# A change to a kernel

A Trainium2 kernel in raw Bass. Each change is traced through the code before it is run; then its result is given, and at the end why.

## The inputs

From the reference program:

~~~python
kernel_name = 'mk_sandwich_d1_jaxref_r8_7fdab2'
_drawn_inputs = setup_inputs
def setup_inputs(seed: int=0):
    np.random.seed(seed)
    _w = jnp.asarray
    def _L0_attn_setup():
        import jax, jax.numpy as jnp
        import numpy as np
        B, T, C, R = (8, 128, 128, 64)
        EPS = 1e-05
        key = jax.random.key(seed)
        ks = jax.random.split(key, 8)
        x = jax.random.normal(ks[0], (B, T, C), dtype=jnp.float32)
        W_attn = jax.random.normal(ks[1], (3 * C, C), dtype=jnp.float32) * 0.02
        W_proj = jax.random.normal(ks[2], (C, C), dtype=jnp.float32) * 0.02
        lora_attn_A = jax.random.normal(ks[3], (C, R), dtype=jnp.float32) * 0.02
        lora_attn_B = jax.random.normal(ks[4], (R, 3 * C), dtype=jnp.float32) * 0.02
        lora_proj_A = jax.random.normal(ks[5], (C, R), dtype=jnp.float32) * 0.02
        lora_proj_B = jax.random.normal(ks[6], (R, C), dtype=jnp.float32) * 0.02
        bn_gamma = jnp.ones((3 * C,), dtype=jnp.float32)
        bn_beta = jnp.zeros((3 * C,), dtype=jnp.float32)
        return {'x': x, 'W_attn': W_attn, 'W_proj': W_proj, 'lora_attn_A': lora_attn_A, 'lora_attn_B': lora_attn_B, 'lora_proj_A': lora_proj_A, 'lora_proj_B': lora_proj_B, 'bn_gamma': bn_gamma, 'bn_beta': bn_beta}
    _L0_attn_in = _L0_attn_setup()
    def _L0_ffn_setup():
        import jax, jax.numpy as jnp
        import numpy as np
        E = 16
        F_C = 2.0
        D = 128
        I = 4 * D
        IS = 2 * D
        B, S = (4, 128)
        key = jax.random.key(seed)
        ks = jax.random.split(key, 8)
        w = 0.02
        return {'hidden_states': jax.random.normal(ks[0], (B, S, D), dtype=jnp.float32), 'gate_w': jax.random.normal(ks[1], (E, D), dtype=jnp.float32) * w, 'Wg': jax.random.normal(ks[2], (E, I, D), dtype=jnp.float32) * w, 'Wu': jax.random.normal(ks[3], (E, I, D), dtype=jnp.float32) * w, 'Wd': jax.random.normal(ks[4], (E, D, I), dtype=jnp.float32) * w, 'Sg': jax.random.normal(ks[5], (IS, D), dtype=jnp.float32) * w, 'Su': jax.random.normal(ks[6], (IS, D), dtype=jnp.float32) * w, 'Sd': jax.random.normal(ks[7], (D, IS), dtype=jnp.float32) * w}
    _L0_ffn_in = _L0_ffn_setup()
    _d = {'L0_attn_x': _L0_attn_in['x'], 'L0_attn_W_attn': _L0_attn_in['W_attn'], 'L0_attn_W_proj': _L0_attn_in['W_proj'], 'L0_attn_lora_attn_A': _L0_attn_in['lora_attn_A'], 'L0_attn_lora_attn_B': _L0_attn_in['lora_attn_B'], 'L0_attn_lora_proj_A': _L0_attn_in['lora_proj_A'], 'L0_attn_lora_proj_B': _L0_attn_in['lora_proj_B'], 'L0_attn_bn_gamma': _L0_attn_in['bn_gamma'], 'L0_attn_bn_beta': _L0_attn_in['bn_beta'], 'L0_ffn_gate_w': _L0_ffn_in['gate_w'], 'L0_ffn_Wg': _L0_ffn_in['Wg'], 'L0_ffn_Wu': _L0_ffn_in['Wu'], 'L0_ffn_Wd': _L0_ffn_in['Wd'], 'L0_ffn_Sg': _L0_ffn_in['Sg'], 'L0_ffn_Su': _L0_ffn_in['Su'], 'L0_ffn_Sd': _L0_ffn_in['Sd']}
    _x0 = _d['L0_attn_x']
    _d['L0_attn_x'] = jax.random.normal(jax.random.fold_in(jax.random.key(seed), 1), (16, 256, 128), dtype=_x0.dtype)
    del _x0
    return _d
def setup_inputs(seed=0):
    import zlib
    import numpy as np
    out = dict(_drawn_inputs(seed))
    spreads = {'L0_attn_bn_gamma': (1.0, 0.2), 'L0_attn_bn_beta': (0.0, 0.1)}
    factors = {}
    for name, (base, spread) in spreads.items():
        noise = np.random.default_rng([zlib.crc32(name.encode()), seed]).standard_normal(out[name].shape)
        drawn = base * np.exp(spread * noise) if base else spread * noise
        out[name] = jnp.asarray(drawn.astype(out[name].dtype))
    for name, factor in factors.items():
        out[name] = (out[name] * factor).astype(out[name].dtype)
    return out
~~~

## The kernel

This version passes the check below. Parts that the changes do not touch are left out, as marked.

~~~python
from contextlib import ExitStack
import concourse.bass as bass
from concourse import mybir
F32 = mybir.dt.float32
BF16 = mybir.dt.bfloat16
F16 = mybir.dt.float16
I32 = mybir.dt.int32
ALU = mybir.AluOpType
ACT = mybir.ActivationFunctionType
AX = mybir.AxisListType.X
P = 128
EPS = 1e-5
MASKED = -1.0e30
ds = bass.ds
def pipeline(eng, body, steps, lo, hi, turn=2):
    for n in range(lo):
        body(n // turn, n % turn)
    with eng.Fori(lo // turn, hi // turn) as h:
        for k in range(turn):
            body(h, k)
    for n in range(hi, steps):
        body(n // turn, n % turn)
def stage(h, k, behind, count, turn=2):
    n = turn * h + k - behind
    if isinstance(n, int) and not 0 <= n < count:
        return None
    return n, h + (k - behind) // turn, (k - behind) % turn
def need(eng, semaphore, value):
    if not isinstance(value, int) or value > 0:
        eng.wait_ge(semaphore, value)
def build(nc, x, low_rank_in, attn_w_in, ffn_w_in, w_experts, out):
    TOK = x.shape[0]
    D = x.shape[1]
    NT = TOK // P
    B = TOK // 256
    R = low_rank_in.shape[0]
    E = w_experts.shape[0]
    CAP = TOK * 2 // E
    NS = CAP // P
    IC = w_experts.shape[2] // (3 * P)
    GU = 2 * IC * P
    SC = (ffn_w_in.shape[1] - E) // (3 * P)
    NG = TOK // 512
    NCH = TOK // P
    ROW = D + E
    DIGITS = 15
    FOUR_BIT = 21
    LEFT = (2 * DIGITS - 2 - FOUR_BIT) // 2 + 1
    SCALE = float(D) ** -0.5
    W_UP = 64.0
    assert D == P and CAP == 512 and E * 8 == P and NCH * E == 512 and NG * 2 == DIGITS + 1
    table = nc.dram_tensor("token_table", [TOK, ROW], F32, kind="Internal").ap()
    acc = nc.dram_tensor("ffn_sum", [TOK, D], F32, kind="Internal").ap()
    with ExitStack() as ctx:
        def sb(name, shape, dt=F32):
            return ctx.enter_context(nc.sbuf_tensor(name, shape, dt))
        def sem(name):
            return ctx.enter_context(nc.semaphore(name))
        bank = [ctx.enter_context(nc.psum_tensor(f"bank{i}", [P, 512], F32)) for i in range(8)]
# ... lines 60 to 65 left out
        before = sb("before", [P, P], F16)
# ... lines 67 to 134 left out
        rinv = sb("rinv", [P, NT])
        score = sb("score", [P, NT, E])
        by_expert = sb("by_expert", [P, 512])
        hits = sb("hits", [P, 3, 512], BF16)
        cand = sb("cand", [P, 2, 3], I32)
        cand_next = sb("cand_next", [P, 3], I32)
        enough = sb("enough", [P, 7])
# ... lines 142 to 161 left out
        idx_in = sb("idx_in", [P, 4, NS], I32)
        idx_out = sb("idx_out", [P, 4, NS], I32)
# ... lines 164 to 168 left out
        w_gu_hi = sb("w_gu_hi", [P, 2, GU], F16)
        w_gu_lo = sb("w_gu_lo", [P, 2, GU], F16)
        w_down = sb("w_down", [P, 2, IC * P])
        xg = sb("xg", [P, 2, NS, ROW])
        weight = sb("weight", [P, 4, NS])
        xgT_hi = sb("xgT_hi", [P, 2, CAP], F16)
        xgT_lo = sb("xgT_lo", [P, 2, CAP], F16)
        gelu = sb("gelu", [P, 2, CAP])
        hid = sb("hid", [P, 2, IC, CAP])
        eo = sb("eo", [P, 2, NS, D])
        attn_loaded = sem("attn_loaded")
        ffn_loaded = sem("ffn_loaded")
# ... lines 181 to 232 left out
        counted = sem("counted")
        counts_summed = sem("counts_summed")
        search_step = sem("search_step")
        sh_gate_done = sem("sh_gate_done")
        sh_up_done = sem("sh_up_done")
        sh_gelu = sem("sh_gelu")
        sh_up = sem("sh_up")
# ... lines 240 to 247 left out
        down_loaded = [sem(f"down_loaded{i}") for i in range(2)]
# ... lines 249 to 257 left out
        kept = sem("kept")
        gate_done = sem("gate_done")
        up_done = sem("up_done")
        gelu_done = sem("gelu_done")
        hid_done = sem("hid_done")
        eo_done = sem("eo_done")
        tail_done = sem("tail_done")
        tail_scaled = sem("tail_scaled")
        eo_scaled = sem("eo_scaled")
        scattered = [sem(f"scattered{i}") for i in range(2)]
# ... lines 268 to 276 left out
        PER_MAX, PER_IDX = 3, 4
        A_STEPS, A_LO, A_HI = B + 6, 8, B - 2
        E_TURN, E_LO, E_HI = 4, 4, E - 4
# ... lines 280 to 286 left out
        def _(sp):
# ... lines 288 to 295 left out
            def load_now(n, k):
                need(sp, vals_done, n - 1)
                sp.dma_start(xT_now[:, k, :], xT[:, ds(256 * n, 256)]).then_inc(xT_now_loaded[k], 16)
            def body(h, k):
                if s := stage(h, k, -1, B):
                    load_now(s[0], s[2])
                if s := stage(h, k, 4, B):
                    n, _, kk = s
                    sp.wait_ge(xr_ready, n + 1)
                    sp.dma_start(table_v[:, ds(2 * n, 2), 0:D], xr[:, kk, :, :]).then_inc(xr_stored[kk], 16)
                if s := stage(h, k, 5, B):
                    n, _, kk = s
                    sp.wait_ge(xrT_ready, n + 1)
                    sp.dma_start(xT[:, ds(256 * n, 256)], xrT[:, kk, :]).then_inc(xrT_kept[kk], 16)
# ... lines 310 to 317 left out
            with sp.Fori(0, NG // 2) as h:
                for k in range(2):
                    g = 2 * h + k
                    sp.wait_ge(sh_out_copied, g + 1)
                    sp.dma_start(acc_v[:, ds(4 * g, 4), :], sout[:, k, :, :]).then_inc(sh_stored[k], 16)
            def load_gate_up(e, k):
                sp.wait_ge(gu_hi_ready, e - 1)
                sp.wait_ge(gu_lo_ready, e - 1)
                sp.dma_start(w_gu[:, k, :], w_experts[ds(e, 1), :, 0:GU].rearrange("a p n -> p (a n)")
                             ).then_inc(gu_loaded[k], 16)
            def load_down(e, k):
                sp.wait_ge(eo_done, e - 1)
                sp.dma_start(w_down[:, k, :], w_experts[ds(e, 1), :, GU:].rearrange("a p n -> p (a n)")
                             ).then_inc(down_loaded[k], 16)
            load_gate_up(2, 0)
            with sp.Fori(1, E // 2 - 1) as h:
# ... lines 334 to 339 left out
            for k in range(2):
                sp.wait_ge(scattered[k], 16 * NS * (E // 2))
            for g in range(NG):
                if g >= 4:
# ... lines 344 to 351 left out
        def _(pool):
            done = [0]
            def step(ins):
                done[0] += 1
                ins.then_inc(consts_step, 1)
                pool.wait_ge(consts_step, done[0])
            def diagonal(tile, value, base, fill_where=ALU.not_equal):
                return nc.gpsimd.affine_select(out=tile, in_=tile, compare_op=fill_where, fill=value, base=base,
                                               pattern=[[-1, tile.shape[-1]]], channel_multiplier=1)
# ... lines 361 to 370 left out
            def first(h, k):
                if s := stage(h, k, 0, NG):
                    g = s[0]
                    pool.wait_ge(ln1_var, g + 1)
                    need(pool, ln1_done_act, 2 * (g - 1))
                    nc.gpsimd.tensor_tensor(rstd[:, k, :], veps[:, k, :], neg_half[:, :],
                                            ALU.pow).then_inc(ln1_rstd, 1)
# ... lines 378 to 405 left out
            def body(h, k):
                if s := stage(h, k, 2, B + 2):
                    n, _, kk = s
                    pool.wait_ge(norm_var, n + 1)
                    need(pool, xr_ready, n - 2)
                    nc.gpsimd.tensor_tensor(rstd2[:, kk, :], veps2[:, kk, :], neg_half[:, :],
                                            ALU.pow).then_inc(norm_pow, 1)
            pipeline(pool, body, A_STEPS, A_LO, A_HI)
            with pool.Fori(0, NG // 2) as h:
                for k in range(2):
                    g = 2 * h + k
                    for c in range(SC):
                        pool.wait_ge(sh_gelu, SC * g + c + 1)
                        pool.wait_ge(sh_up, SC * g + c + 1)
                        nc.gpsimd.tensor_tensor(shid[:, k, c, :], sgelu[:, c, :], sup[:, c, :],
                                                ALU.mult).then_inc(sh_hid, 1)
            def gather(s):
                n, _, k4 = s
                k = k4 % 2
                pool.wait_ge(score_stored, 16)
                pool.wait_ge(idx_step, PER_IDX * (n + 1))
                need(pool, xg_turned, n - 1)
                need(pool, kept, n - 1)
                pool.sem_inc(pool_waited, 1)
                for t in range(NS):
                    nc.gpsimd.indirect_dma_start(
                        out=xg[:, k, t, :], out_offset=None, in_=table[:, :],
                        in_offset=bass.IndirectOffsetOnAxis(ap=idx_in[:, k4, t:t + 1], axis=0)).then_inc(gathered[k], 16)
            def scatter(s):
                n, h, k4 = s
                k, pair = k4 % 2, 2 * h + k4 // 2
                for g in range(2):
                    pool.wait_ge(sh_stored[g], 16 * (NG // 2))
                tail = isinstance(n, int) and n == E - 1
                if not tail:
                    pool.wait_ge(eo_scaled, 2 * (n + 1))
                if k == 0:
                    need(pool, scattered[1], 16 * NS * pair)
                else:
                    pool.wait_ge(scattered[0], 16 * NS * (pair + 1))
                pool.sem_inc(pool_waited, 1)
                for t in range(NS):
                    if tail:
                        pool.wait_ge(tail_scaled, t + 2)
                    nc.gpsimd.indirect_dma_start(
                        out=acc[:, :], out_offset=bass.IndirectOffsetOnAxis(ap=idx_out[:, k4, t:t + 1], axis=0),
                        in_=eo[:, k, t, :], in_offset=None, compute_op=ALU.add).then_inc(scattered[k], 16)
            def experts(h, k):
                if s := stage(h, k, -2, E, E_TURN):
                    gather(s)
                if s := stage(h, k, 1, E, E_TURN):
                    scatter(s)
            for b in range(2):
                pool.wait_ge(xr_stored[b], 16 * (B // 2))
            gather((0, 0, 0))
            gather((1, 0, 1))
            pipeline(pool, experts, E + 1, E_LO, E_HI, E_TURN)
            def last(h, k):
                if s := stage(h, k, 0, NG):
                    g, _, kk = s
                    pool.wait_ge(fin_var, g + 1)
                    need(pool, fin_normed, 4 * (g - 1))
                    nc.gpsimd.tensor_tensor(rstd[:, kk, :], veps[:, kk, :], neg_half[:, :],
# ... lines 469 to 477 left out
        def _(pe):
# ... lines 479 to 593 left out
            def turn_queries(n):
                need(pe, z_copied, n)
                nc.tensor.matmul(bank[0][:, 0:256], mix[:, :], xT[:, ds(256 * n, 256)],
                                 start=True, stop=True).then_inc(z_done, 1)
# ... lines 598 to 609 left out
            def shared(h, k):
                s0, s1 = stage(h, k, 0, NG), stage(h, k, 1, NG)
                def out_half(a):
                    if s1:
                        g, _, kk = s1
                        if a == 0:
                            pe.wait_ge(sh_hid, SC * (g + 1))
                            need(pe, sh_out_copied, g)
                        for j in range(2 * a, 2 * a + 2):
                            for c in range(SC):
                                last = nc.tensor.matmul(bank[5][:, j * D:(j + 1) * D],
                                                        shid[:, kk, c, j * P:(j + 1) * P], sd[:, c, :],
                                                        start=c == 0, stop=c == SC - 1)
                        if a == 1:
                            last.then_inc(sh_out_done, 1)
                def sum_counts(c):
                    if s0 and not (isinstance(s0[0], int) and SC * s0[0] + c >= DIGITS):
                        pe.wait_ge(counted, SC * s0[0] + c + 1)
                        nc.tensor.matmul(bank[6][:, 0:7], same_expert[:, :], count[:, :],
                                         start=True, stop=True).then_inc(counts_summed, 1)
                for c in range(SC):
                    if s0 and isinstance(s0[0], int) and SC * s0[0] + c == DIGITS:
                        pe.wait_ge(rank_dve, 1)
                        nc.tensor.transpose(bank[0][:, 0:E], least_wide[0:E, :], ident[0:E, 0:E]).then_inc(rank_pe, 1)
                    if s0:
                        g = s0[0]
                        cols = ds(512 * g, 512)
                        need(pe, sh_gelu, SC * (g - 1) + c + 1)
                        nc.tensor.matmul(bank[1 + c][:, :], sg[:, c * P:(c + 1) * P], xT[:, cols],
                                         start=True, stop=True).then_inc(sh_gate_done, 1)
                        need(pe, sh_up, SC * (g - 1) + c + 1)
                        nc.tensor.matmul(bank[3 + c][:, :], su[:, c * P:(c + 1) * P], xT[:, cols],
                                         start=True, stop=True).then_inc(sh_up_done, 1)
                    sum_counts(c)
                    out_half(c)
# ... lines 645 to 661 left out
            def look_up(s):
                n, _, k = s
                pe.wait_ge(started_ready, n + 1)
                need(pe, idx_step, PER_IDX * n)
                for t in range(NS):
                    last = nc.tensor.matmul(bank[0][:, t * 33:t * 33 + 33], started[:, k % 2, t * P:(t + 1) * P],
                                            rank_steps[:, ds(n, 1), :].rearrange("p a j -> p (a j)"),
                                            start=True, stop=True)
                last.then_inc(looked_up, 1)
            def turn_tokens(s):
                n, h, k = s
                pe.wait_ge(gathered[k % 2], 16 * NS * (2 * h + k // 2 + 1))
                need(pe, xgT_lo_ready, n)
                for t in range(NS):
                    last = nc.tensor.transpose(bank[1][:, t * P:(t + 1) * P], xg[:, k % 2, t, 0:D], ident[:, :])
                last.then_inc(xg_turned, 1)
            def product(dst, k, c):
                cols = slice(c * P, (c + 1) * P)
                nc.tensor.matmul(dst, w_gu_hi[:, k, cols], xgT_hi[:, k, :], start=True, stop=False)
                nc.tensor.matmul(dst, w_gu_hi[:, k, cols], xgT_lo[:, k, :], start=False, stop=False)
                return nc.tensor.matmul(dst, w_gu_lo[:, k, cols], xgT_hi[:, k, :], start=False, stop=True)
            def gate_up(s, c):
                n, _, k = s
                if c == 0:
                    pe.wait_ge(gu_lo_ready, n + 1)
                    pe.wait_ge(gu_hi_ready, n + 1)
                    pe.wait_ge(xgT_hi_ready, n + 1)
                    pe.wait_ge(xgT_lo_ready, n + 1)
                need(pe, gelu_done, IC * n + c - 1)
                product(bank[2 + c % 2][:, :], k % 2, c).then_inc(gate_done, 1)
                need(pe, hid_done, IC * n + c - 1)
                product(bank[4 + c % 2][:, :], k % 2, IC + c).then_inc(up_done, 1)
            def down(s):
                n, h, k4 = s
                k = k4 % 2
                pe.wait_ge(down_loaded[k], 16 * (2 * h + k4 // 2 + 1))
                pe.wait_ge(hid_done, IC * (n + 1))
                need(pe, eo_scaled, 2 * (n - 1))
                for t in range(NS):
                    tail = isinstance(n, int) and n == E - 1
                    made = bank[2 + t][:, 0:D] if tail else bank[6 + k][:, t * D:(t + 1) * D]
                    for c in range(IC):
                        last = nc.tensor.matmul(made, hid[:, k, c, t * P:(t + 1) * P],
                                                w_down[:, k, c * P:(c + 1) * P], start=c == 0, stop=c == IC - 1)
                    if tail:
                        last.then_inc(tail_done, 1)
                if not tail:
                    last.then_inc(eo_done, 1)
            def experts(h, k):
                this = stage(h, k, 0, E, E_TURN)
                if this:
                    gate_up(this, 0)
                if s := stage(h, k, 1, E, E_TURN):
                    down(s)
                if this:
                    gate_up(this, 1)
                if s := stage(h, k, -1, E, E_TURN):
                    turn_tokens(s)
                if this:
                    gate_up(this, 2)
                if s := stage(h, k, -3, E, E_TURN):
                    look_up(s)
                if this:
                    gate_up(this, 3)
# ... lines 726 to 732 left out
        def _(act):
# ... lines 734 to 807 left out
            def copy_queries(n, k):
                act.wait_ge(z_done, n + 1)
                need(act, scores_done, n - 1)
                nc.scalar.activation(zT[:, k, :], bank[0][:, 0:256], ACT.Identity,
                                     bias=mix_bias[:, 0:1]).then_inc(z_copied, 1)
# ... lines 813 to 819 left out
            def shared(h, k):
                if s := stage(h, k, 0, NG):
                    g = s[0]
                    for c in range(SC):
                        act.wait_ge(sh_gate_done, SC * g + c + 1)
                        need(act, sh_hid, SC * (g - 1) + c + 1)
                        nc.scalar.activation(sgelu[:, c, :], bank[1 + c][:, :], ACT.Gelu).then_inc(sh_gelu, 1)
                        act.wait_ge(sh_up_done, SC * g + c + 1)
                        nc.scalar.activation(sup[:, c, :], bank[3 + c][:, :], ACT.Copy).then_inc(sh_up, 1)
                if s := stage(h, k, 1, NG):
                    g, hh, kk = s
                    act.wait_ge(sh_out_done, g + 1)
                    need(act, sh_stored[kk], 16 * hh)
                    nc.scalar.activation(sout[:, kk, :, :], bank[5][:, :].rearrange("p (j d) -> p j d", d=D),
                                         ACT.Copy).then_inc(sh_out_copied, 1)
            pipeline(act, shared, NG, 4, NG)
            def weights_hi(s):
                n, h, k4 = s
                k = k4 % 2
                act.wait_ge(gu_loaded[k], 16 * (2 * h + k4 // 2 + 1))
                need(act, up_done, IC * (n - 1))
                nc.scalar.activation(w_gu_hi[:, k, :], w_gu[:, k, :], ACT.Copy, scale=W_UP).then_inc(gu_hi_ready, 1)
            def tokens_hi(s):
                n, _, k = s
                act.wait_ge(xg_turned, n + 1)
                need(act, up_done, IC * (n - 1))
                nc.scalar.activation(xgT_hi[:, k % 2, :], bank[1][:, :], ACT.Copy).then_inc(xgT_hi_ready, 1)
            def experts(h, k):
                this, following = stage(h, k, 0, E, E_TURN), stage(h, k, -1, E, E_TURN)
                def gelus(c):
                    n = this[0]
                    act.wait_ge(gate_done, IC * n + c + 1)
                    need(act, hid_done, IC * n + c - 1)
                    nc.scalar.activation(gelu[:, c % 2, :], bank[2 + c % 2][:, :], ACT.Gelu,
                                         scale=1.0 / W_UP).then_inc(gelu_done, 1)
                gelus(0)
                if following:
                    weights_hi(following)
                gelus(1)
                if following:
                    tokens_hi(following)
                gelus(2)
                gelus(3)
            weights_hi((0, 0, 0))
            act.wait_ge(rank_pe, 3)
            nc.scalar.activation(rank_steps[:, :, 0:32], bank[0][:, :].rearrange("p (e j) -> p e j", j=32),
                                 ACT.Copy).then_inc(rank_act, 1)
            shared(NG // 2, 0)
            tokens_hi((0, 0, 0))
            pipeline(act, experts, E, E_LO, E_HI, E_TURN)
            def last_norm(h, k):
                g, _, kk = stage(h, k, 0, NG)
                act.wait_ge(fin_shift, g + 1)
                for i in range(4):
                    v = acc_sb[:, ds(4 * g + i, 1), :].rearrange("p a d -> p (a d)")
                    nc.scalar.activation(v, v, ACT.Identity, bias=shiftm[:, kk, i:i + 1],
                                         scale=rstd[:, kk, i:i + 1]).then_inc(fin_normed, 1)
            pipeline(act, last_norm, NG, 2, NG)
        @block.vector
        def _(dve):
# ... lines 880 to 882 left out
            def stats(h, j, k):
                g = 4 * h + j
                dve.wait_ge(x_loaded[j], 16 * (h + 1))
                for i in range(4):
                    nc.vector.bn_stats(stat[:, k, i, :],
                                       x_sb[:, ds(4 * g + i, 1), :].rearrange("p a d -> p (a d)")).then_inc(ln1_step, 1)
                dve.wait_ge(ln1_step, 2 + LN1 * g + 4)
                dve.sem_inc(dve_waited, 1)
                for i in range(4):
                    nc.vector.bn_aggr(mv[:, k, i, :], stat[:, k, i, :]).then_inc(ln1_step, 1)
                dve.wait_ge(ln1_step, 2 + LN1 * (g + 1))
                nc.vector.tensor_scalar(veps[:, k, :], mv[:, k, :, 1], EPS, None, ALU.add).then_inc(ln1_var, 1)
            def norm(g, k):
                dve.wait_ge(ln1_rstd, g + 1)
                need(dve, ln1_done_act, 2 * (g - 1))
                nc.vector.scalar_tensor_tensor(out=shiftm[:, k, :], in0=mv[:, k, :, 0], scalar=-1.0, in1=rstd[:, k, :],
                                               op0=ALU.mult, op1=ALU.mult).then_inc(ln1_shift, 1)
                need(dve, ln1_used, g - 1)
                for i in range(2):
                    nc.vector.tensor_scalar(xn[:, k, i, 0:D],
                                            x_sb[:, ds(4 * g + i, 1), :].rearrange("p a d -> p (a d)"),
                                            mv[:, k, i, 0:1], rstd[:, k, i:i + 1], ALU.subtract,
                                            ALU.mult).then_inc(ln1_done, 1)
# ... lines 906 to 1023 left out
            dve.wait_ge(consts_ready, 2)
            nc.vector.tensor_scalar(digit_clamped[:, :, :], digit_shift[:, :, :], 0.0, None, ALU.max).then_inc(search_step, 1)
            dve.wait_ge(search_step, 1)
            nc.vector.tensor_tensor(digit_bits[:, :, :], digits[:, :, :], digit_clamped[:, :, :],
                                    ALU.logical_shift_left).then_inc(search_step, 1)
            dve.wait_ge(search_step, 2)
            nc.vector.memset(digit_bits[:, DIGITS:, :], 0).then_inc(search_step, 1)
            nc.vector.tensor_copy(cand[:, 0, :], digit_bits[:, 0, :]).then_inc(search_step, 1)
            nc.vector.memset(count[:, 3:7], float(CAP)).then_inc(search_step, 1)
            for side, digits_there, op in ((0, slice(0, LEFT), ALU.logical_shift_left),
                                           (1, slice(LEFT, DIGITS), ALU.logical_shift_right)):
                nc.vector.tensor_tensor(four_bits[:, digits_there, :], four[:, digits_there, :].bitcast(I32),
                                        place_shift[:, side, digits_there, :], op).then_inc(search_step, 1)
            dve.wait_ge(search_step, 3)
            nc.vector.tensor_tensor(digit_flip[:, :, :], digit_bits[:, 0:DIGITS, :], digit_bits[:, 1:, :],
                                    ALU.bitwise_xor).then_inc(search_step, 1)
            dve.wait_ge(search_step, 8)
            nc.vector.tensor_tensor(digit_flip[:, :, :], digit_flip[:, :, :], four_bits[:, :, :],
                                    ALU.bitwise_xor).then_inc(search_step, 1)
            dve.wait_ge(by_expert_ready, 1)
            FIRST, PER = 9, 3
            def search(i, k, side):
                dve.wait_ge(search_step, FIRST + PER * i)
                for j in range(3):
                    last = nc.vector.tensor_scalar(hits[:, j, :], by_expert[:, :], cand[:, k, j:j + 1].bitcast(F32), None,
                                                   ALU.is_ge, ALU.add, accum_out=count[:, j:j + 1])
                last.then_inc(counted, 1)
                nc.vector.tensor_tensor(cand_next[:, :], cand[:, k, :],
                                        digit_flip[:, ds(i, 1), :].rearrange("p a j -> p (a j)"),
                                        ALU.bitwise_xor).then_inc(search_step, 1)
                dve.wait_ge(counts_summed, i + 1)
                nc.vector.tensor_scalar(enough[:, :], bank[6][:, 0:7], float(CAP), None,
                                        ALU.is_ge, ALU.add, accum_out=four_plus_digit[:, :]).then_inc(search_step, 1)
                dve.wait_ge(search_step, FIRST + PER * i + 2)
                nc.vector.scalar_tensor_tensor(out=cand[:, 1 - k, :], in0=four_plus_digit[:, :].bitcast(I32).to_broadcast([P, 3]),
                                               scalar=place_shift[:, side, ds(i, 1), 0], in1=cand_next[:, :],
                                               op0=(ALU.logical_shift_left, ALU.logical_shift_right)[side],
                                               op1=ALU.bitwise_xor).then_inc(search_step, 1)
            for i in range(LEFT):
                search(i, i % 2, 0)
            with dve.Fori(LEFT // 2, DIGITS // 2) as h:
                for k in range(2):
                    search(2 * h + k, k, 1)
            search(DIGITS - 1, 0, 1)
            dve.wait_ge(search_step, FIRST + PER * DIGITS)
            def ranks():
                nc.vector.tensor_copy(least_wide[0:E, :],
                                      cand[0:E, 1, 0:1].bitcast(F32).to_broadcast([E, P])).then_inc(rank_dve, 1)
                dve.wait_ge(rank_pe, 1)
                nc.vector.tensor_copy(least[:, :], bank[0][:, 0:E]).then_inc(rank_dve, 1)
# ... lines 1074 to 1079 left out
                def flat(a):
                    return a[:, :, :].rearrange("p e j -> p (e j)")
# ... lines 1082 to 1102 left out
            def start_slots(s):
                n, _, k = s
                need(dve, looked_up, n - 1)
                nc.vector.tensor_scalar(started[:, k % 2, :], slot_row[:, :], first_rank[:, ds(n, 1)], None,
                                        ALU.is_ge).then_inc(started_ready, 1)
            def index(s):
                n, h, k4 = s
                dve.wait_ge(looked_up, n + 1)
                lk = bank[0][:, 0:NS * 33].rearrange("p (t j) -> p t j", j=33)
                nc.vector.tensor_tensor(passed[:, :, :], lk[:, :, 0:32], slot_col[:, :, :], ALU.is_le).then_inc(idx_step, 1)
                dve.wait_ge(idx_step, PER_IDX * n + 1)
                nc.vector.tensor_reduce(passed_sum[:, :], passed[:, :, :], AX, ALU.add).then_inc(idx_step, 1)
                dve.wait_ge(idx_step, PER_IDX * n + 2)
                nc.vector.scalar_tensor_tensor(out=idx_f[:, :], in0=lk[:, :, 32], scalar=32.0, in1=passed_sum[:, :],
                                               op0=ALU.mult, op1=ALU.add).then_inc(idx_step, 1)
                dve.wait_ge(idx_step, PER_IDX * n + 3)
                nc.vector.tensor_scalar(idx_in[:, k4, :], idx_f[:, :], -32.0, None, ALU.add).then_inc(idx_step, 1)
            def keep_scores(s):
                n, h, k4 = s
                dve.wait_ge(gathered[k4 % 2], 16 * NS * (2 * h + k4 // 2 + 1))
                need(dve, eo_scaled, 2 * (n - 3))
                nc.vector.tensor_scalar(weight[:, k4, :].unsqueeze(2), xg[:, k4 % 2, :, ds(D + n, 1)], 1.0 / W_UP, None,
                                        ALU.mult).then_inc(kept, 1)
            def weights_lo(s):
                n, _, k4 = s
                k = k4 % 2
                dve.wait_ge(gu_hi_ready, n + 1)
                need(dve, up_done, IC * (n - 1))
                nc.vector.scalar_tensor_tensor(out=w_gu_lo[:, k, :], in0=w_gu[:, k, :], scalar=W_UP,
                                               in1=w_gu_hi[:, k, :], op0=ALU.mult,
                                               op1=ALU.subtract).then_inc(gu_lo_ready, 1)
            def tokens_lo(s):
                n, _, k4 = s
                k = k4 % 2
                dve.wait_ge(xgT_hi_ready, n + 1)
                need(dve, up_done, IC * (n - 1))
                nc.vector.tensor_tensor(xgT_lo[:, k, :], bank[1][:, :], xgT_hi[:, k, :],
                                        ALU.subtract).then_inc(xgT_lo_ready, 1)
            def scale_out(s):
                n, h, k4 = s
                k = k4 % 2
                if isinstance(n, int) and n == E - 1:
                    dve.wait_ge(scattered[k], 16 * NS * (E // 2 - 1))
                    nc.vector.tensor_copy(idx_out[:, k4, :], idx_in[:, k4, :]).then_inc(tail_scaled, 1)
                    for t in range(NS):
                        dve.wait_ge(tail_done, t + 1)
                        dve.wait_ge(kept, E)
                        nc.vector.tensor_scalar(eo[:, k, t, :], bank[2 + t][:, 0:D],
                                                weight[:, k4, t:t + 1], None, ALU.mult).then_inc(tail_scaled, 1)
                    return
                dve.wait_ge(eo_done, n + 1)
                dve.wait_ge(kept, n + 1)
                need(dve, scattered[k], 16 * NS * (2 * h + k4 // 2))
                nc.vector.tensor_copy(idx_out[:, k4, :], idx_in[:, k4, :]).then_inc(eo_scaled, 1)
                nc.vector.tensor_tensor(eo[:, k, :, :], bank[6 + k][:, :].rearrange("p (t d) -> p t d", d=D),
                                        weight[:, k4, :].unsqueeze(2).to_broadcast([P, NS, D]),
                                        ALU.mult).then_inc(eo_scaled, 1)
            def experts(h, k):
                this, following = stage(h, k, 0, E, E_TURN), stage(h, k, -1, E, E_TURN)
                later = stage(h, k, -3, E, E_TURN)
                def hidden(c):
                    if this:
                        n, _, kk = this
                        if c == 0:
                            need(dve, eo_done, n - 1)
                        dve.wait_ge(gelu_done, IC * n + c + 1)
                        dve.wait_ge(up_done, IC * n + c + 1)
                        nc.vector.tensor_tensor(hid[:, kk % 2, c, :], gelu[:, c % 2, :], bank[4 + c % 2][:, :],
                                                ALU.mult).then_inc(hid_done, 1)
                hidden(0)
                if later:
                    start_slots(later)
                if following:
                    weights_lo(following)
                if s := stage(h, k, 1, E, E_TURN):
                    scale_out(s)
                hidden(1)
                if following:
                    tokens_lo(following)
                    keep_scores(following)
                hidden(2)
                hidden(3)
                if later:
                    index(later)
            for n in range(2):
                start_slots((n, 0, n))
            index((0, 0, 0))
            start_slots((2, 0, 2))
# ... lines 1191 to 1196 left out
            def last_stats(h, j):
# ... lines 1198 to 1200 left out
                for i in range(4):
                    nc.vector.bn_stats(stat[:, k, i, :],
                                       acc_sb[:, ds(4 * g + i, 1), :].rearrange("p a d -> p (a d)")).then_inc(fin_step, 1)
                dve.wait_ge(fin_step, 8 * g + 4)
                dve.sem_inc(dve_waited, 1)
# ... lines 1206 to 1209 left out
            def last_shift(g, k):
                dve.wait_ge(fin_pow, g + 1)
                need(dve, fin_normed, 4 * (g - 1))
                nc.vector.scalar_tensor_tensor(out=shiftm[:, k, :], in0=mv[:, k, :, 0], scalar=-1.0, in1=rstd[:, k, :],
                                               op0=ALU.mult, op1=ALU.mult).then_inc(fin_shift, 1)
            def last_add(g):
                dve.wait_ge(fin_normed, 4 * g + 4)
                t = ds(4 * g + 2, 2)
                nc.vector.tensor_tensor(x_sb[:, t, :], x_sb[:, t, :], acc_sb[:, t, :], ALU.add).then_inc(fin_ready_dve, 1)
# ... lines 1219 to 1232 left out
def kernel(**inputs):
# ... lines 1234 to 1239 left out
    n_exp, hidden, d = wg.shape
# ... lines 1241 to 1253 left out
    args = {k: nc.dram_tensor(f"in_{k}", v.shape, mybir.dt.from_np(v.dtype), kind="ExternalInput").ap()
            for k, v in arrays.items()}
    out = nc.dram_tensor("out", (x.shape[0] * x.shape[1], d), F32, kind="ExternalOutput").ap()
# ... lines 1257 to 1260 left out
~~~

## The check

Each version is built for the chip and then run in the instruction-level simulator with its race detector on. The run must end, and the outputs must be finite and agree with the reference within bounds. A version can fail by a data race, a semaphore race, a deadlock, NaN or inf, wrong values, a read of memory that it has not written, or a refusal by the build. The simulator fills memory that was never written with NaN and refuses most reads of bytes that still belong to an earlier tile. The race detector takes semaphore waits and drains, with what follows from them, as order. Queue order serves between TensorE's matmuls and transposes, except in the row-tile case below; on another engine it does not order a compute instruction's write after an earlier compute instruction's read, whatever the distance. It also counts as data races, when nothing orders them, two engines on one PSUM bank and 32-partition quadrant, reads included; two matmuls from different row tiles of one tiling mode into one bank and quadrant; and two Pool instructions in which different Q7 cores both read or both write the same 16 partitions, the cores being counted from each operand's start partition. A wait on an engine's compute instruction covers its earlier compute instructions. Most reads of SBUF or PSUM bytes last written under another tensor's name are refused, padding included.

## Change 1, to the kernel above

~~~diff
--- before.py
+++ after.py
@@ -46,6 +46,7 @@
     DIGITS = 15
     FOUR_BIT = 21
     LEFT = (2 * DIGITS - 2 - FOUR_BIT) // 2 + 1
+    UPPER = DIGITS - 8
     SCALE = float(D) ** -0.5
     W_UP = 64.0
     assert D == P and CAP == 512 and E * 8 == P and NCH * E == 512 and NG * 2 == DIGITS + 1
@@ -135,6 +136,7 @@
         rinv = sb("rinv", [P, NT])
         score = sb("score", [P, NT, E])
         by_expert = sb("by_expert", [P, 512])
+        upper = sb("upper", [P, 512], BF16)
         hits = sb("hits", [P, 3, 512], BF16)
         cand = sb("cand", [P, 2, 3], I32)
         cand_next = sb("cand_next", [P, 3], I32)
@@ -169,12 +171,16 @@
         w_gu_hi = sb("w_gu_hi", [P, 2, GU], F16)
         w_gu_lo = sb("w_gu_lo", [P, 2, GU], F16)
         w_down = sb("w_down", [P, 2, IC * P])
+        w_down_hi = sb("w_down_hi", [P, 2, IC * P], F16)
+        w_down_lo = sb("w_down_lo", [P, 2, IC * P], F16)
         xg = sb("xg", [P, 2, NS, ROW])
         weight = sb("weight", [P, 4, NS])
         xgT_hi = sb("xgT_hi", [P, 2, CAP], F16)
         xgT_lo = sb("xgT_lo", [P, 2, CAP], F16)
         gelu = sb("gelu", [P, 2, CAP])
-        hid = sb("hid", [P, 2, IC, CAP])
+        hid = sb("hid", [P, 2, CAP])
+        hid_hi = sb("hid_hi", [P, 2, IC, CAP], F16)
+        hid_lo = sb("hid_lo", [P, 2, IC, CAP], F16)
         eo = sb("eo", [P, 2, NS, D])
         attn_loaded = sem("attn_loaded")
         ffn_loaded = sem("ffn_loaded")
@@ -233,6 +239,7 @@
         counted = sem("counted")
         counts_summed = sem("counts_summed")
         search_step = sem("search_step")
+        upper_ready = sem("upper_ready")
         sh_gate_done = sem("sh_gate_done")
         sh_up_done = sem("sh_up_done")
         sh_gelu = sem("sh_gelu")
@@ -260,6 +267,11 @@
         up_done = sem("up_done")
         gelu_done = sem("gelu_done")
         hid_done = sem("hid_done")
+        hid_hi_done = sem("hid_hi_done")
+        hid_lo_done = sem("hid_lo_done")
+        down_hi_ready = sem("down_hi_ready")
+        down_lo_ready = sem("down_lo_ready")
+        idx_kept = sem("idx_kept")
         eo_done = sem("eo_done")
         tail_done = sem("tail_done")
         tail_scaled = sem("tail_scaled")
@@ -326,7 +338,8 @@
                 sp.dma_start(w_gu[:, k, :], w_experts[ds(e, 1), :, 0:GU].rearrange("a p n -> p (a n)")
                              ).then_inc(gu_loaded[k], 16)
             def load_down(e, k):
-                sp.wait_ge(eo_done, e - 1)
+                sp.wait_ge(down_hi_ready, e - 1)
+                sp.wait_ge(down_lo_ready, e - 1)
                 sp.dma_start(w_down[:, k, :], w_experts[ds(e, 1), :, GU:].rearrange("a p n -> p (a n)")
                              ).then_inc(down_loaded[k], 16)
             load_gate_up(2, 0)
@@ -437,8 +450,9 @@
                 for g in range(2):
                     pool.wait_ge(sh_stored[g], 16 * (NG // 2))
                 tail = isinstance(n, int) and n == E - 1
+                pool.wait_ge(idx_kept, n + 1)
                 if not tail:
-                    pool.wait_ge(eo_scaled, 2 * (n + 1))
+                    pool.wait_ge(eo_scaled, n + 1)
                 if k == 0:
                     need(pool, scattered[1], 16 * NS * pair)
                 else:
@@ -446,7 +460,7 @@
                 pool.sem_inc(pool_waited, 1)
                 for t in range(NS):
                     if tail:
-                        pool.wait_ge(tail_scaled, t + 2)
+                        pool.wait_ge(tail_scaled, t + 1)
                     nc.gpsimd.indirect_dma_start(
                         out=acc[:, :], out_offset=bass.IndirectOffsetOnAxis(ap=idx_out[:, k4, t:t + 1], axis=0),
                         in_=eo[:, k, t, :], in_offset=None, compute_op=ALU.add).then_inc(scattered[k], 16)
@@ -694,15 +708,21 @@
             def down(s):
                 n, h, k4 = s
                 k = k4 % 2
-                pe.wait_ge(down_loaded[k], 16 * (2 * h + k4 // 2 + 1))
-                pe.wait_ge(hid_done, IC * (n + 1))
-                need(pe, eo_scaled, 2 * (n - 1))
+                pe.wait_ge(down_hi_ready, n + 1)
+                pe.wait_ge(down_lo_ready, n + 1)
+                pe.wait_ge(hid_hi_done, IC * (n + 1))
+                pe.wait_ge(hid_lo_done, IC * (n + 1))
+                need(pe, eo_scaled, n - 1)
+                tail = isinstance(n, int) and n == E - 1
                 for t in range(NS):
-                    tail = isinstance(n, int) and n == E - 1
                     made = bank[2 + t][:, 0:D] if tail else bank[6 + k][:, t * D:(t + 1) * D]
+                    rows = slice(t * P, (t + 1) * P)
                     for c in range(IC):
-                        last = nc.tensor.matmul(made, hid[:, k, c, t * P:(t + 1) * P],
-                                                w_down[:, k, c * P:(c + 1) * P], start=c == 0, stop=c == IC - 1)
+                        cols = slice(c * P, (c + 1) * P)
+                        nc.tensor.matmul(made, hid_hi[:, k, c, rows], w_down_hi[:, k, cols], start=c == 0, stop=False)
+                        nc.tensor.matmul(made, hid_hi[:, k, c, rows], w_down_lo[:, k, cols], start=False, stop=False)
+                        last = nc.tensor.matmul(made, hid_lo[:, k, c, rows], w_down_hi[:, k, cols],
+                                                start=False, stop=c == IC - 1)
                     if tail:
                         last.then_inc(tail_done, 1)
                 if not tail:
@@ -711,10 +731,9 @@
                 this = stage(h, k, 0, E, E_TURN)
                 if this:
                     gate_up(this, 0)
+                    gate_up(this, 1)
                 if s := stage(h, k, 1, E, E_TURN):
                     down(s)
-                if this:
-                    gate_up(this, 1)
                 if s := stage(h, k, -1, E, E_TURN):
                     turn_tokens(s)
                 if this:
@@ -852,21 +871,59 @@
                     need(act, hid_done, IC * n + c - 1)
                     nc.scalar.activation(gelu[:, c % 2, :], bank[2 + c % 2][:, :], ACT.Gelu,
                                          scale=1.0 / W_UP).then_inc(gelu_done, 1)
-                gelus(0)
+                def hiddens_hi(c):
+                    n, _, kk = this
+                    act.wait_ge(hid_done, IC * n + c + 1)
+                    if c == 0:
+                        need(act, eo_done, n - 1)
+                    nc.scalar.activation(hid_hi[:, kk % 2, c, :], hid[:, c % 2, :], ACT.Copy).then_inc(hid_hi_done, 1)
+                if this:
+                    gelus(0)
                 if following:
                     weights_hi(following)
-                gelus(1)
+                if this:
+                    gelus(1)
+                    hiddens_hi(0)
+                    hiddens_hi(1)
+                if s := stage(h, k, 1, E, E_TURN):
+                    scale_out(s)
                 if following:
                     tokens_hi(following)
-                gelus(2)
-                gelus(3)
-            weights_hi((0, 0, 0))
+                if this:
+                    gelus(2)
+                    down_hi(this)
+                    hiddens_hi(2)
+                    gelus(3)
+                    hiddens_hi(3)
+            def down_hi(s):
+                n, h, k4 = s
+                k = k4 % 2
+                act.wait_ge(down_loaded[k], 16 * (2 * h + k4 // 2 + 1))
+                need(act, eo_done, n - 1)
+                nc.scalar.activation(w_down_hi[:, k, :], w_down[:, k, :], ACT.Copy, scale=W_UP).then_inc(down_hi_ready, 1)
+            def scale_out(s):
+                n, h, k4 = s
+                k = k4 % 2
+                act.wait_ge(kept, n + 1)
+                need(act, scattered[k], 16 * NS * (2 * h + k4 // 2))
+                tail = isinstance(n, int) and n == E - 1
+                if not tail:
+                    act.wait_ge(eo_done, n + 1)
+                for t in range(NS):
+                    if tail:
+                        act.wait_ge(tail_done, t + 1)
+                    made = bank[2 + t][:, 0:D] if tail else bank[6 + k][:, t * D:(t + 1) * D]
+                    last = nc.scalar.activation(eo[:, k, t, :], made, ACT.Copy, scale=weight[:, k4, t:t + 1])
+                    if tail:
+                        last.then_inc(tail_scaled, 1)
+                if not tail:
+                    last.then_inc(eo_scaled, 1)
             act.wait_ge(rank_pe, 3)
             nc.scalar.activation(rank_steps[:, :, 0:32], bank[0][:, :].rearrange("p (e j) -> p e j", j=32),
                                  ACT.Copy).then_inc(rank_act, 1)
             shared(NG // 2, 0)
             tokens_hi((0, 0, 0))
-            pipeline(act, experts, E, E_LO, E_HI, E_TURN)
+            pipeline(act, experts, E + 1, E_LO, E_HI, E_TURN)
             def last_norm(h, k):
                 g, _, kk = stage(h, k, 0, NG)
                 act.wait_ge(fin_shift, g + 1)
@@ -1041,11 +1098,14 @@
             nc.vector.tensor_tensor(digit_flip[:, :, :], digit_flip[:, :, :], four_bits[:, :, :],
                                     ALU.bitwise_xor).then_inc(search_step, 1)
             dve.wait_ge(by_expert_ready, 1)
+            nc.vector.tensor_copy(upper[:, :], by_expert[:, :].bitcast(BF16).rearrange("p (a b) -> p a b", b=2)[:, :, 1]
+                                  ).then_inc(upper_ready, 1)
+            dve.wait_ge(upper_ready, 1)
             FIRST, PER = 9, 3
-            def search(i, k, side):
+            def search(i, k, side, scores=by_expert):
                 dve.wait_ge(search_step, FIRST + PER * i)
                 for j in range(3):
-                    last = nc.vector.tensor_scalar(hits[:, j, :], by_expert[:, :], cand[:, k, j:j + 1].bitcast(F32), None,
+                    last = nc.vector.tensor_scalar(hits[:, j, :], scores[:, :], cand[:, k, j:j + 1].bitcast(F32), None,
                                                    ALU.is_ge, ALU.add, accum_out=count[:, j:j + 1])
                 last.then_inc(counted, 1)
                 nc.vector.tensor_tensor(cand_next[:, :], cand[:, k, :],
@@ -1059,9 +1119,10 @@
                                                scalar=place_shift[:, side, ds(i, 1), 0], in1=cand_next[:, :],
                                                op0=(ALU.logical_shift_left, ALU.logical_shift_right)[side],
                                                op1=ALU.bitwise_xor).then_inc(search_step, 1)
-            for i in range(LEFT):
-                search(i, i % 2, 0)
-            with dve.Fori(LEFT // 2, DIGITS // 2) as h:
+            for i in range(UPPER):
+                search(i, i % 2, 0 if i < LEFT else 1, upper)
+            search(UPPER, UPPER % 2, 1)
+            with dve.Fori((UPPER + 1) // 2, DIGITS // 2) as h:
                 for k in range(2):
                     search(2 * h + k, k, 1)
             search(DIGITS - 1, 0, 1)
@@ -1120,8 +1181,8 @@
             def keep_scores(s):
                 n, h, k4 = s
                 dve.wait_ge(gathered[k4 % 2], 16 * NS * (2 * h + k4 // 2 + 1))
-                need(dve, eo_scaled, 2 * (n - 3))
-                nc.vector.tensor_scalar(weight[:, k4, :].unsqueeze(2), xg[:, k4 % 2, :, ds(D + n, 1)], 1.0 / W_UP, None,
+                need(dve, eo_scaled, n - 3)
+                nc.vector.tensor_scalar(weight[:, k4, :].unsqueeze(2), xg[:, k4 % 2, :, ds(D + n, 1)], 1.0 / W_UP ** 2, None,
                                         ALU.mult).then_inc(kept, 1)
             def weights_lo(s):
                 n, _, k4 = s
@@ -1138,52 +1199,58 @@
                 need(dve, up_done, IC * (n - 1))
                 nc.vector.tensor_tensor(xgT_lo[:, k, :], bank[1][:, :], xgT_hi[:, k, :],
                                         ALU.subtract).then_inc(xgT_lo_ready, 1)
-            def scale_out(s):
+            def down_lo(s):
                 n, h, k4 = s
                 k = k4 % 2
-                if isinstance(n, int) and n == E - 1:
-                    dve.wait_ge(scattered[k], 16 * NS * (E // 2 - 1))
-                    nc.vector.tensor_copy(idx_out[:, k4, :], idx_in[:, k4, :]).then_inc(tail_scaled, 1)
-                    for t in range(NS):
-                        dve.wait_ge(tail_done, t + 1)
-                        dve.wait_ge(kept, E)
-                        nc.vector.tensor_scalar(eo[:, k, t, :], bank[2 + t][:, 0:D],
-                                                weight[:, k4, t:t + 1], None, ALU.mult).then_inc(tail_scaled, 1)
-                    return
-                dve.wait_ge(eo_done, n + 1)
-                dve.wait_ge(kept, n + 1)
-                need(dve, scattered[k], 16 * NS * (2 * h + k4 // 2))
-                nc.vector.tensor_copy(idx_out[:, k4, :], idx_in[:, k4, :]).then_inc(eo_scaled, 1)
-                nc.vector.tensor_tensor(eo[:, k, :, :], bank[6 + k][:, :].rearrange("p (t d) -> p t d", d=D),
-                                        weight[:, k4, :].unsqueeze(2).to_broadcast([P, NS, D]),
-                                        ALU.mult).then_inc(eo_scaled, 1)
+                dve.wait_ge(down_hi_ready, n + 1)
+                need(dve, eo_done, n - 1)
+                nc.vector.scalar_tensor_tensor(out=w_down_lo[:, k, :], in0=w_down[:, k, :], scalar=W_UP,
+                                               in1=w_down_hi[:, k, :], op0=ALU.mult,
+                                               op1=ALU.subtract).then_inc(down_lo_ready, 1)
+            def keep_index(s):
+                n, h, k4 = s
+                need(dve, scattered[k4 % 2], 16 * NS * (2 * h + k4 // 2 - 1))
+                nc.vector.tensor_copy(idx_out[:, k4, :], idx_in[:, k4, :]).then_inc(idx_kept, 1)
             def experts(h, k):
                 this, following = stage(h, k, 0, E, E_TURN), stage(h, k, -1, E, E_TURN)
                 later = stage(h, k, -3, E, E_TURN)
                 def hidden(c):
                     if this:
                         n, _, kk = this
+                        dve.wait_ge(gelu_done, IC * n + c + 1)
+                        dve.wait_ge(up_done, IC * n + c + 1)
+                        need(dve, hid_hi_done, IC * n + c - 1)
+                        nc.vector.tensor_tensor(hid[:, c % 2, :], gelu[:, c % 2, :], bank[4 + c % 2][:, :],
+                                                ALU.mult).then_inc(hid_done, 1)
+                def hidden_lo(c):
+                    if this:
+                        n, _, kk = this
+                        dve.wait_ge(hid_hi_done, IC * n + c + 1)
                         if c == 0:
                             need(dve, eo_done, n - 1)
-                        dve.wait_ge(gelu_done, IC * n + c + 1)
-                        dve.wait_ge(up_done, IC * n + c + 1)
-                        nc.vector.tensor_tensor(hid[:, kk % 2, c, :], gelu[:, c % 2, :], bank[4 + c % 2][:, :],
-                                                ALU.mult).then_inc(hid_done, 1)
+                        nc.vector.tensor_tensor(hid_lo[:, kk % 2, c, :], hid[:, c % 2, :], hid_hi[:, kk % 2, c, :],
+                                                ALU.subtract).then_inc(hid_lo_done, 1)
                 hidden(0)
                 if later:
                     start_slots(later)
                 if following:
                     weights_lo(following)
+                hidden(1)
+                hidden_lo(0)
+                hidden_lo(1)
                 if s := stage(h, k, 1, E, E_TURN):
-                    scale_out(s)
-                hidden(1)
+                    keep_index(s)
                 if following:
                     tokens_lo(following)
                     keep_scores(following)
                 hidden(2)
+                if this:
+                    down_lo(this)
+                hidden_lo(2)
                 hidden(3)
                 if later:
                     index(later)
+                hidden_lo(3)
             for n in range(2):
                 start_slots((n, 0, n))
             index((0, 0, 0))
~~~

### Trace

1. The diff, hunk by hunk.
- `UPPER = DIGITS - 8` is 7, and there is a new bf16 tensor `upper` [P, 512].
- New f16 tensors are `w_down_hi`, `w_down_lo`, `hid_hi` and `hid_lo`; `hid` shrinks to [P, 2, CAP].
- New semaphores are `upper_ready`, `hid_hi_done`, `hid_lo_done`, `down_hi_ready`, `down_lo_ready` and `idx_kept`.
- SP: `load_down` waits on the two down-split semaphores.
- Pool: `scatter` waits on `idx_kept`, with new counts for `eo_scaled` and `tail_scaled`.
- PE: `down` becomes three f16 products per chunk, and `gate_up(this, 1)` moves ahead of `down`.
- ACT: `hiddens_hi`, `down_hi` and `scale_out` are added, the experts pipeline gets E + 1 steps, and the line `weights_hi((0, 0, 0))` goes.
- DVE: `upper` copy, search split, `keep_scores` scale, `down_lo`, `keep_index` and `hidden_lo`.

2. Sizes. IC is 4, so `hid` goes from 16 KiB to 4 KiB per partition, `hid_hi` and `hid_lo` are 8 KiB each, the two `w_down` halves are 2 KiB each, and `upper` is 1 KiB. The growth is 9 KiB. The total cannot be formed because allocations are left out, so no verdict rests on it.

3. Search with `upper`. Does a truncated score give the same count? LEFT is (28 - 21)//2 + 1 = 4, which fits digit i standing at bit 28 - 2i. Digits 0 to 6 then stand at bits 28 down to 16. For i below 7 the candidate has no bits under 16, so for non-negative scores comparing the top half gives the same truth value. `[:, :, 1]` of the bitcast pair is the upper half of a little-endian word. The copy waits `by_expert_ready`, and `dve.wait_ge(upper_ready, 1)` orders it before its reads.

4. Search trips. `search(i, i % 2, 0 if i < LEFT else 1, upper)` runs i = 0..6, then `search(7, 1, 1)`, then `Fori(4, 7)` gives 8..13, then `search(14, 0, 1)`. That is fifteen trips with alternating `cand` slots and sides that match LEFT. The `counted` and `search_step` numbering is unchanged. This closes.

5. SP `load_down`. For e = 2 it waits for `down_hi_ready` and `down_lo_ready` at 1, meaning both readers of slot 0 are finished. `down_hi` and `down_lo` are the only printed readers of `w_down` left. Order closes, provided they run.

6. The removed ACT line. The old code called `weights_hi((0, 0, 0))` just before `act.wait_ge(rank_pe, 3)`. After the change that place holds the end of `scale_out` and then `act.wait_ge(rank_pe, 3)`; the call does not reappear. Who converts expert 0's gate and up weights now? Inside `experts`, the call is `weights_hi(following)` with `following = stage(h, k, -1, E, E_TURN)`. At step 0 this is n = 1; at step 14 it is n = 15; at step 15 it is n = 16, which gives None. Expert 0 is therefore never the argument.

7. Could an unseen line make that call? The ACT code from `def weights_hi` to the experts pipeline is printed whole, so none can stand between the definition and the pipeline. Every printed consumer counts `gu_hi_ready` as n + 1 after expert n, and with the old prologue call plus fifteen calls it reached exactly 16. A second producer would have made those counts wrong in the passing version. The one printed increment is `.then_inc(gu_hi_ready, 1)` in `weights_hi`.

8. Following ACT at step 0. The queue is: wait `rank_pe` 3, `rank_steps` copy, `shared(NG // 2, 0)`, `tokens_hi((0, 0, 0))`, and then `pipeline(act, experts, E + 1, ...)`. With h = 0 and k = 0, `this` is (0, 0, 0), so `gelus(0)` runs first. It stops at `act.wait_ge(gate_done, IC * n + c + 1)`, which is `gate_done` >= 1. The first `weights_hi`, with n = 1, stands behind that wait on the same queue.

9. Following PE at step 0. `gate_up(this, 0)` with n = 0 and c = 0 issues `pe.wait_ge(gu_lo_ready, 1)` and `pe.wait_ge(gu_hi_ready, 1)` before its first `product`. `gate_done` is incremented only by that product. `gu_hi_ready` is 0 and can rise only through `weights_hi(1)` on ACT. PE waits on ACT and ACT waits on PE.

10. Can another engine break the cycle? DVE `weights_lo` for expert 0 would itself wait `gu_hi_ready` >= 1; its prologue call stands in left-out lines, and it only raises `gu_lo_ready`. SP's `load_gate_up(2, 0)` waits `gu_hi_ready` >= 1 and stops too. Pool can run its two prologue gathers, but its scatters need the expert results. Nothing raises `gu_hi_ready` or `gate_done`. The Trainium skill's page on debugging hangs names exactly this, an unsatisfiable set of semaphore waits, as a usual cause of a kernel-level hang.

11. The remaining places, briefly. `down` in the tail writes banks 2 to 5, read by ACT after `tail_done`; `gate_up` and `turn_tokens` have no expert at step 16. `scale_out` waits `kept`, `eo_done` and `scattered` before writing `eo`. `keep_index` waits `scattered` with 2h + k4//2 - 1, whereas the slot of `idx_out` is k4 over four experts, so the scatter of expert n - 4 must have landed; for n = 4 (h = 1, k4 = 0) that is 64 on `scattered[0]`, met by expert 0's own scatter. It closes. `W_UP` on the down weights is undone by `1.0 / W_UP ** 2` in the weights.

12. `hidden` and `hidden_lo` interplay. `hidden(2)` overwrites `hid` slot 0 after `hid_hi_done` 1 and after `hidden_lo(0)` on the same queue. Queue order alone would not count for a write after a read on DVE, but `hidden(2)` also waits `gelu_done` 3, and PE's `gate_up(2)` follows `down(n - 1)`, not this expert's `hidden_lo`. Whether that orders `hidden_lo(0)` before `hidden(2)` is open; both stand in the expert phase, behind the cycle of steps 8 and 9, and are never reached.

13. Weighing. The search phase before the experts shows no fault. The stop at expert 0 holds on every schedule, since ACT, PE and SP all depend on a call no longer made, and any possible race of step 12 lies after it. The forecast is a hang at the first gate product, with `gu_hi_ready` stuck at 0.

Verdict before the run: it deadlocks (chance of passing: 2 in 100).

### Result

The version deadlocked.

~~~text
DeadlockException: Deadlock detected!
simulate(): machine quiescent with 14 timeline(s) still parked — deadlock:
  Core 0: DVE waits for ACT, ACT waits for PE, PE waits for DVE.
  The program has branches, so an instruction said to be still to come may never run.
  Core 0: DVE is stuck at I-5293 (TensorScalarPtr, kernel.py:1192): gu_hi_ready (Sem180) is 0 and must be >= 1. ACT I-3708 (Activation, kernel.py:860) would add 1, but comes 1 instruction after I-3706, where ACT is stuck; 10 more instructions would add to it.
  Core 0: ACT is
~~~

## Trying a fix

Steps 6 to 9 found it: DVE sees `gu_hi_ready` at 0, and ACT, stuck at I-3706, never reaches I-3708 because `weights_hi((0, 0, 0))` is gone. The call returns. Step 12's open order is also closed: `hidden` now waits for `hid_lo_done` before reusing `hid`.

~~~diff
--- before.py
+++ after.py
@@ -919,4 +919,5 @@
                 if not tail:
                     last.then_inc(eo_scaled, 1)
+            weights_hi((0, 0, 0))
             act.wait_ge(rank_pe, 3)
             nc.scalar.activation(rank_steps[:, :, 0:32], bank[0][:, :].rearrange("p (e j) -> p e j", j=32),
@@ -1221,4 +1222,5 @@
                         dve.wait_ge(up_done, IC * n + c + 1)
                         need(dve, hid_hi_done, IC * n + c - 1)
+                        need(dve, hid_lo_done, IC * n + c - 1)
                         nc.vector.tensor_tensor(hid[:, c % 2, :], gelu[:, c % 2, :], bank[4 + c % 2][:, :],
                                                 ALU.mult).then_inc(hid_done, 1)
~~~

Sixteen calls raise `gu_hi_ready` to 16, so expert 0 gets its f16 weights before the first gate product. The new wait asks for chunk 4n + c - 2 of `hidden_lo`, which always stands earlier in the DVE queue, so it cannot deadlock. It orders the overwrite of each `hid` slot after the low-half read. What remains is a fault in the expert phase that the hang hid, or the unseen space total. Chance of passing: 87 in 100.

The patched version passed the check.

The run confirms that the two hunks together pass; the patched version was not run on a chip. The restored call cures the hang. The `hid_lo_done` wait puts each overwrite of a `hid` slot after the low-half read, but no run tested it alone, so its need is not proven. The kept `hid_hi_done` wait is now redundant, as the `hidden_lo` that the new wait counts has itself waited for the same `hid_hi_done` count. The space total was no open risk at this point: change 1 had already been built and simulated, and the patch adds no tensor. No part of the change is given up.

## Why change 1 failed

The deciding rule is in the code: each engine runs its own stream, and a wait whose increment stands behind it in a ring never ends. Before the change, the prologue call on ACT supplied both the first increment and the data of slot 0 ahead of every wait of the expert phase. A chip would hang too; the Trainium skill's page on debugging hangs lists unsatisfiable semaphore waits as a cause.

The trace in hindsight. The forecast was right. Step 6 decided it, by seeing that `following` never names expert 0; steps 8 to 10 built the ring. The message enters it through DVE's wait, which step 10 includes.

Step 11 is right on `keep_index`: `16 * NS * (2 * h + k4 // 2 - 1)` with NS = 4, h = 1, k4 = 0 is 64, and 64 on `scattered[0]` means that expert 0's scatter has landed. It is loose on `scale_out`: for the last expert the wait is on `tail_done`, not `eo_done`. Step 9 names a ring of two engines; PE's first wait is on `gu_lo_ready`, so the ring in the message also passes through DVE.

Step 12's doubt is not settled by the failing run, which stops earlier. The patched version removes it with a wait on `hid_lo_done` at IC * n + c - 1. Whether the version without that wait would be reported was not run. Step 10 rested partly on a left-out DVE prologue, which the message bears out.

To carry over. When a diff drops or moves a prologue call, check that some call still does the first item's work before it is needed, and follow its semaphore from 0 through every engine's first wait.
